# Two layers mixing head attention, gated long convolutions and routed top-two experts

A Trainium2 kernel in raw Bass, and a series of changes to it. Each change is traced through the code, then its result is given.

The kernel writes one program per engine, and semaphores alone order the engines against each other. Layer 0 handles 64 token tiles as 32 pairs: per step `b` the tensor engine projects pair `b + 2` and transposes heads, the scalar engine evacuates PSUM and takes exponentials, and the vector engine forms `scores`, `weighted` values and `add_heads`. Pairs live in four `qkv` slots and two slots each of `prod` and `S`; below `OWN` = 11 the vector engine forms the query-key products itself, and from pair 11 on Pool does. From step `T_FIRST` = 10 each step also runs up to three of the 71 expert tiles through `rows_X`, `hidden`, `gelus`, `expert_out` and `expert_evac`, and Pool scatters their outputs. Layer 1 then projects, convolves and gates, with experts routed again.

## The inputs

The reference program's inputs, by name, type and shape:

~~~text
L0_attn_x: float32 [32, 256, 128]
L0_attn_Wq: float32 [128, 128]
L0_attn_bq: float32 [128]
L0_attn_Wdown: float32 [128, 32]
L0_attn_bdown: float32 [32]
L0_attn_Wup: float32 [32, 256]
L0_attn_bup: float32 [256]
L0_attn_Wout: float32 [128, 128]
L0_attn_bout: float32 [128]
L0_ffn_W_gate: float32 [128, 8]
L0_ffn_W_in: float32 [8, 128, 512]
L0_ffn_b_in: float32 [8, 512]
L0_ffn_W_out: float32 [8, 512, 128]
L0_ffn_b_out: float32 [8, 128]
L1_attn_W_in: float32 [128, 384]
L1_attn_b_in: float32 [384]
L1_attn_k0: float32 [1, 128, 128]
L1_attn_k1: float32 [1, 128, 128]
L1_attn_gamma: float32 [128]
L1_attn_beta: float32 [128]
L1_attn_W_out: float32 [128, 128]
L1_attn_b_out: float32 [128]
L1_ffn_gate_w: float32 [8, 128]
L1_ffn_w1: float32 [8, 128, 512]
L1_ffn_b1: float32 [8, 512]
L1_ffn_w2: float32 [8, 512, 128]
L1_ffn_b2: float32 [8, 128]
~~~

## The kernel

This version passes the check below. Parts that the changes do not touch are left out, as marked.

~~~python
import concourse.bass as bass
from concourse import mybir
from contextlib import ExitStack
P = 128
BATCH, TIME, D = 32, 256, 128
BLKS = TIME // P
NT = BATCH * BLKS
H, DH = 16, 8
LAT = 32
E, HID = 8, 512
MK = HID // P
FT = 256
FR = FT // P
NF = 2 * NT * P // FT + E - 1
NFL = NF
DR = D + 1
FILL = 8
NFILL = -(-NF * FT // (FILL * P))
TOKS = NT * P
TAPS = 128
SCALE = float(DH) ** -0.5
EPS = 1e-5
BIG = 3.0e38
C_ID, C_TRI, C_R8, C_THR, C_IOTA = 0, P, 2 * P, 2 * P + E, 2 * P + E + NT * P // FT
C_M1 = C_IOTA + NFL
C_M2 = C_M1 + 1
C_END = C_M2 + 1
NTHR = NT * P // FT
W_Q, W_G0, W_O0, W_IN1, W_G1, W_O1, W_GAM, W_BET, W_END = 0, 128, 136, 264, 648, 656, 784, 785, 786
R_BQ, R_BUP, R_BO0, R_BIN1, R_BO1, R_END = 0, 128, 384, 512, 896, 1024
B_QKV, B_O0, B_O1, B_IN1, B_END = 0, 3 * D, 4 * D, 5 * D, 8 * D
WCAT = HID + MK * D + MK
NPAIR = NT // 2
NG = NT // 4
OWN = 11
T_FIRST = 10
PER_STEP = 3
def tiles_of(b):
    f0 = PER_STEP * (b - T_FIRST)
    return [f for f in range(max(f0, 0), min(f0 + PER_STEP, NF))] if b >= T_FIRST else []
LAST_STEP = max(NPAIR + 2, T_FIRST + (NF - 1) // PER_STEP)
def mixed_layers(nc, x, consts, w128, w32, rows, moe0, bout0, moe1, bout1, kpad0, kpad1, out):
    fp32, bf16, i32, u32 = mybir.dt.float32, mybir.dt.bfloat16, mybir.dt.int32, mybir.dt.uint32
    ALU, ACT, AX = mybir.AluOpType, mybir.ActivationFunctionType, mybir.AxisListType
    ds = bass.ds
    ctx = ExitStack()
    with ctx:
        def sb(name, shape, dt=fp32):
            return ctx.enter_context(nc.sbuf_tensor(name, shape, dt))
        def sem(name):
            return ctx.enter_context(nc.semaphore(name))
        def dram(name, shape, dt=fp32):
            return nc.dram_tensor(name, shape, dt, kind="Internal").ap()
# ... lines 54 to 58 left out
        X = sb("X", [P, NT, D])
        XN = sb("XN", [P, NT, DR])
        BG = sb("BG", [P, 16384])
        FF = sb("FF", [P, 8736])
        TPB = sb("TPB", [P, 4104])
# ... lines 64 to 97 left out
        S = BG[:, 13312:14336].rearrange("p (s n) -> p s n", s=2)
# ... lines 99 to 101 left out
        O = BG[:, 14432:14688]
        On = BG[:, 14688:15456].rearrange("p (s n) -> p s n", s=3)
        OT = BG[:, 15456:15712]
# ... lines 105 to 110 left out
        V = BG[:, 0:8192]
        X1 = BG[:, 8192:16384]
        R = X1.rearrange("p (j d) -> p j d", d=D)
# ... lines 114 to 128 left out
        brow = TPB[0:3, 1024:1024 + B_END]
        qkv = TPB[:, 0:3072].rearrange("p (s t n) -> p s t n", s=4, t=2)
        pat = TPB[:, 3072:3072 + FILL * DR]
        patr = pat.rearrange("p (r d) -> p r d", r=FILL)
        tp = [a.rearrange("p (c n) -> p c n", c=8) for a in (TPB[:, 0:2048], TPB[:, 2048:4096], FF[:, 5664:7712])]
        ps = [ctx.enter_context(nc.psum_tensor(f"ps{i}", [P, 512], fp32)) for i in range(8)]
        psH = ps[0:4]
        psT, psY, psQ, psA = ps[4:8]
        psC = [psQ, psA]
        s_x = [sem(f"x_loaded{i}") for i in range(4)]
        s_cst = sem("weights_loaded")
        s_w3 = sem("kv_weights_loaded")
        s_set = sem("setup_done")
        s_wps = sem("fused_weights_psum")
        s_bps = sem("bias_psum")
        s_brow = sem("bias_rows_ready")
        s_b3 = sem("bias_parts_ready")
        s_pst = sem("pool_part_step")
        s_pat = sem("fill_pattern_ready")
# ... lines 148 to 171 left out
        s_gelu = sem("hidden_ready")
        s_Y = sem("expert_out_psum")
        s_yev = sem("expert_out_ready")
        s_ysc = [sem(f"expert_out_scattered{i}") for i in range(4)]
        s_yl = [sem(f"token_outputs_loaded{i}") for i in range(4)]
        s_xp = [sem(f"xp_loaded{i}") for i in range(4)]
        s_qps = sem("qkv_psum")
        s_qkv = sem("qkv_ready")
        s_pp = sem("pool_product_halves")
        s_sub = sem("scores_ready")
        s_exp = sem("probs_ready")
        s_pv = sem("values_weighted")
        s_on = sem("heads_ready")
        s_ot = sem("heads_transposed")
        s_otsb = sem("headsT_ready")
        s_ao = sem("attention_out_psum")
        s_xup = sem("attention_added")
        s_scaled = sem("expert_outputs_scaled")
        s_comb = sem("combined")
# ... lines 191 to 213 left out
        YW = 8 * 2 * D
        def wait(eng, s, n):
            if n > 0:
                eng.wait_ge(s, n)
        def qk_product(eng, b, t, h0=0, n=H):
            q = qkv[:, b % 4, t, h0 * DH:(h0 + n) * DH].rearrange("p (h e) -> p h e", h=n)
            k = qkv[:, b % 4, t, D:2 * D].rearrange("p (g e) -> p g e", g=H)
            o = t * 2048 + h0 * D
            return eng.tensor_tensor(
                prod[:, b % 2, o:o + n * D].rearrange("p (h g e) -> p h g e", h=n, g=H),
                q[:, :, None, :].to_broadcast([P, n, H, DH]), k[:, None, :, :].to_broadcast([P, n, H, DH]), ALU.mult)
        @block.sync
        def _(sp):
# ... lines 227 to 230 left out
            def fill(layer, c):
                sp.dma_start(fill_v[layer][c, :, :], pat).then_inc(s_zf[layer], 16)
            def load_xp(m):
                wait(sp, s_qps, 2 * (m - 4) + 2)
                sp.dma_start(xp[:, m % 4, :], xt_pairs[m // 2, m % 2, :, :]).then_inc(s_xp[m % 4], 16)
            sp.wait_ge(s_pat, 1)
# ... lines 237 to 249 left out
            def load_rows(layer, f):
                G = layer * NF + f
                sp.dma_start(xs[:, G % 4, :, :].rearrange("p r n -> p (r n)"), sx_v[layer][f, :, :])\
                    .then_inc(s_xs[G % 4], 16)
            def load_weights(layer, f):
                G = layer * NF + f
                e = sp.value_load(eid[0:1, f:f + 1], min_val=0, max_val=E - 1)
                sp.dma_start(wc[:, G % 4, :], moe[layer][ds(e, 1), :, :].rearrange("a p n -> p (a n)"))\
                    .then_inc(s_w[G % 4], 16)
                sp.dma_start(bo[0:3, G % 4, :], bo3_d[layer][:, ds(e * D, D)]).then_inc(s_w[G % 4], 16)
            def first_tiles(layer):
                sp.wait_ge(s_route, layer + 1)
                for f in range(4):
                    load_weights(layer, f)
                sp.wait_ge(s_sc, 16 * 2 * NT * (layer + 1))
                for f in range(4):
                    load_rows(layer, f)
            def tile_ahead(layer, f):
                sp.wait_ge(s_yev, layer * NF + f - 3)
                load_rows(layer, f)
                load_weights(layer, f)
            def load_outputs(layer):
# ... lines 272 to 274 left out
                for i in range(8):
                    if layer == 0 and i == 0:
                        sp.wait_ge(s_sub, NPAIR)
                    if layer == 1 and i == 0:
                        sp.wait_ge(s_cev, 32)
                    wait(sp, s_comb, 8 * layer + i - 3 if i >= 4 else 0)
                    sp.dma_start(Yr[layer][:, i % 4, :, :].rearrange("p c n -> p (c n)"),
                                 y_v[layer][:, i * YW:(i + 1) * YW]).then_inc(s_yl[i % 4], 16)
# ... lines 283 to 298 left out
            def conv_matrices(cv):
                for n in range(D // 8):
                    N = 16 * cv + n
                    wait(sp, s_cmm, N - 2)
                    if N == 2:
                        sp.wait_ge(s_pps, NT)
                    src = bass.AP(kpad[cv].tensor, n * (8 * 3 * TAPS) + cv, [[1, P], [3 * TAPS, 8], [1, 2 * P]])
                    sp.dma_start(tp[N % 3], src).then_inc(s_tp[N % 3], 16)
# ... lines 307 to 327 left out
        def _(pool):
            psteps = [0]
            def plink(ins):
                psteps[0] += 1
                ins.then_inc(s_pst, 1)
                pool.wait_ge(s_pst, psteps[0])
            def in_three_parts(dst, src, n):
                m1 = cst[0:3, C_M1:C_M1 + 1].to_broadcast([3, n])
                m2 = cst[0:3, C_M2:C_M2 + 1].to_broadcast([3, n])
                plink(pool.tensor_copy(partb[:, 0:n], src))
                plink(pool.tensor_tensor(parts[:, 0:n], partb[:, 0:n], m1, ALU.mult))
                plink(pool.tensor_tensor(part[:, 0:n], parts[:, 0:n], src, ALU.add))
                plink(pool.tensor_copy(partb[:, 0:n], part[:, 0:n]))
                plink(pool.tensor_tensor(parts[:, 0:n], partb[:, 0:n], m2, ALU.mult))
                plink(pool.tensor_tensor(part[:, 0:n], parts[:, 0:n], part[:, 0:n], ALU.add))
                plink(pool.tensor_copy(dst, part[:, 0:n]))
# ... lines 344 to 358 left out
            def scatter(layer):
                pool.wait_ge(s_rows, layer + 1)
                pool.wait_ge(s_zf[layer], 16 * NFILL)
                for k in range(2):
                    wait(pool, s_sc, 16 * NT * (2 * layer + k))
                    plink(pool.tensor_copy(XN[:, :, D].bitcast(u32), tags[:, k, :]))
                    for j in range(NT):
                        pool.indirect_dma_start(
                            sorted_x[layer], bass.IndirectOffsetOnAxis(ap=idx[:, k, j:j + 1], axis=0),
                            XN[:, j, :], None).then_inc(s_sc, 16)
            def scatter_outputs(layer, f):
                G = layer * NF + f
                pool.wait_ge(s_yev, G + 1)
                for r in range(FR):
                    pool.indirect_dma_start(
                        y_d[layer], bass.IndirectOffsetOnAxis(ap=yidx[:, G % 4, r:r + 1], axis=0),
                        ys[:, G % 4, r * D:(r + 1) * D], None).then_inc(s_ysc[G % 4], 16)
            scatter(0)
            for b in range(OWN - 1, LAST_STEP + 1):
                late = [f - 3 for f in tiles_of(b) if f >= 3]
                if b + 1 < NPAIR:
                    pool.wait_ge(s_qkv, 2 * (b + 1) + 2)
                    pool.wait_ge(s_on, b - 1)
                    qk_product(pool, b + 1, 0).then_inc(s_pp, 1)
                for f in late[:2]:
                    scatter_outputs(0, f)
                if b + 1 < NPAIR:
                    pool.wait_ge(s_pv, b)
                    qk_product(pool, b + 1, 1).then_inc(s_pp, 1)
                for f in late[2:]:
                    scatter_outputs(0, f)
            for f in range(NF - 3, NF):
# ... lines 391 to 395 left out
        def _(act):
# ... lines 397 to 400 left out
            for layer in range(2):
                act.dma_start(boutf[:, layer, :], bout_d[layer].rearrange("(a e) d -> a (e d)", a=1)
                              .to_broadcast([3, E * D])).then_inc(s_bf, 16)
            def copy_xT(layer, g):
                G = layer * NG + g
                act.wait_ge(s_tr, G + 1)
                wait(act, s_gate, G - 1)
                if layer == 0:
                    wait(act, s_xtst[g % 2], 16 * (g // 2))
                act.copy(xT[:, g % 2, :], psH[g % 2][:, :]).then_inc(s_xt, 1)
            def std_dev(n, src, j0, j1):
                act.wait_ge(s_var, n)
                act.activation(sdev[:, j0:j1], src[:, j0:j1], ACT.Sqrt).then_inc(s_rstd, 1)
            def rows_T(layer, f):
                G = layer * NF + f
                act.wait_ge(s_XT, G + 1)
                wait(act, s_H, 2 * (G - 2) + 2)
                act.copy(xsT[:, G % 2, :], psT[:, 0:FT]).then_inc(s_xsT, 1)
            def gelus(layer, f):
                G = layer * NF + f
                wait(act, s_Y, G - 1)
                for m in range(MK):
                    if m % 2 == 0:
                        act.wait_ge(s_H, 2 * G + 1 + m // 2)
                    g = act.activation(hT[:, G % 2, m, :], psH[2 * (G % 2) + m // 2][:, (m % 2) * FT:(m % 2 + 1) * FT],
                                       ACT.Gelu, bias=wc[:, G % 4, HID + MK * D + m:HID + MK * D + m + 1])
                g.then_inc(s_gelu, 1)
            def expert_evac(layer, f):
                G = layer * NF + f
                act.wait_ge(s_Y, G + 1)
                wait(act, s_ysc[G % 4], 32 * (G // 4))
                act.copy(yidx[:, G % 4, :], xs[:, G % 4, :, D].bitcast(u32))
                act.copy(ys[:, G % 4, :], psY[:, 0:FT]).then_inc(s_yev, 1)
            def evac_qkv(m, t, bank=psQ):
                act.wait_ge(s_qps, 2 * m + t + 1)
                if t == 0:
                    wait(act, s_pv, m - 3)
                act.copy(qkv[:, m % 4, t, :], bank[:, 0:3 * D]).then_inc(s_qkv, 1)
            def pair_heads(b):
                act.wait_ge(s_ot, b + 1)
                wait(act, s_ao, b)
                act.copy(OT, psQ[:, 0:256]).then_inc(s_otsb, 1)
            def pair_exp(b):
                act.wait_ge(s_sub, b + 1)
                act.activation(S[:, b % 2, :], S[:, b % 2, :], ACT.Exp, scale=SCALE).then_inc(s_exp, 1)
            def scale_experts(layer, i):
                act.wait_ge(s_yl[i % 4], 16 * (2 * layer + i // 4 + 1))
                for c in range(8):
                    y1 = Yr[layer][:, i % 4, c, 0:D]
                    t = act.activation(y1, y1, ACT.Copy, scale=wt[:, 0, 8 * i + c:8 * i + c + 1])
                t.then_inc(s_scaled, 1)
            std_dev(1, var, 0, NT // 2)
            std_dev(2, var, NT // 2, NT)
            for g in range(NG):
                copy_xT(0, g)
            for m in range(2):
                for t in range(2):
                    evac_qkv(m, t, psT)
            pair_exp(0)
            act.wait_ge(s_rin, 1)
            act.activation(best[:, 4, :], best[:, 4, :], ACT.Exp).then_inc(s_ex, 1)
            for b in range(LAST_STEP + 1):
                tiles = tiles_of(b)
                if b == T_FIRST:
                    rows_T(0, 0)
                    rows_T(0, 1)
                for c in range(max(len(tiles), 3)):
                    if c < len(tiles):
                        gelus(0, tiles[c])
                    if c == 0 and 3 <= b < NPAIR + 3:
                        pair_heads(b - 3)
                    if c < len(tiles) and tiles[c] > 0:
                        expert_evac(0, tiles[c] - 1)
                    if c in (1, 2) and b + 2 < NPAIR:
                        evac_qkv(b + 2, c - 1)
                    if c < len(tiles) and tiles[c] + 2 < NF:
                        rows_T(0, tiles[c] + 2)
                    if c < len(tiles) and tiles[c] == NF - 1:
                        expert_evac(0, NF - 1)
                    if c == 2 and 1 <= b < NPAIR:
                        pair_exp(b)
            for q in range(4):
                scale_experts(0, 2 * q)
                scale_experts(0, 2 * q + 1)
                if q > 0:
                    for g in range(4 * q - 4, 4 * q):
                        copy_xT(1, g)
                std_dev(3 + q, var, 16 * q, 16 * q + 16)
            std_dev(7, tmp, 0, NT)
            for g in range(12, 16):
                copy_xT(1, g)
            def affine(g):
                s = g % 2
                act.wait_ge(s_htr, g + 1)
                wait(act, s_pps, 4 * (g - 2) + 4)
                if g < 2:
                    act.wait_ge(s_gate, 2 * NG)
                aff = dict(scale=w1s[:, W_GAM:W_GAM + 1], bias=w1s[:, W_BET:W_BET + 1])
                act.activation(xT[:, s, :], psH[s][:, :], ACT.Identity, **aff)
                act.activation(xTr[:, s, :].rearrange("p (k n) -> p k n", k=4),
                               psH[s][:, :].rearrange("p (k n) -> p k n", k=4)[:, :, ::-1],
                               ACT.Identity, **aff).then_inc(s_hT, 1)
            affine(0)
            for g in range(NG):
# ... lines 505 to 511 left out
                for j in range(4 * g, 4 * g + 4):
                    act.wait_ge(s_pps, j + 1)
                    act.copy(VX1j[:, j, :], psH[2 + j % 2][:, 0:2 * D])
                    act.copy(X2j[:, j, :], psH[2 + j % 2][:, 2 * D:3 * D]).then_inc(s_pev, 1)
            rows_T(1, 0)
            rows_T(1, 1)
# ... lines 518 to 524 left out
            def collect(g):
                wait(act, s_ctr, g - 1)
                act.copy(xg[:, g % 2, :].rearrange("p (j d) -> p j d", j=4), Vj[:, 4 * g:4 * g + 4, :])\
                    .then_inc(s_cg, 1)
            def out_T(g):
                act.wait_ge(s_ctr, g + 1)
                wait(act, s_ops, g - 1)
                act.copy(xT[:, g % 2, :], psH[g % 2][:, :]).then_inc(s_cT, 1)
            act.wait_ge(s_cev, 32)
            collect(0)
# ... lines 535 to 541 left out
        def _(pe):
            pe.wait_ge(s_cst, 48)
            pe.wait_ge(s_w3, 16)
            pe.wait_ge(s_set, 1)
            pe.matmul(psT[:, 0:2 * D], w3s[:, 0:P], w3s[:, P:P + 2 * D], start=True, stop=True).then_inc(s_wps, 1)
            one = ones[0:1, :]
            pe.matmul(psY[:, 0:D], one, rws[:, R_BQ:R_BQ + D], start=True, stop=True)
# ... lines 549 to 551 left out
            pe.matmul(psH[2][:, D:2 * D], one, rws[:, R_BO1:R_BO1 + D], start=True, stop=True)
            pe.matmul(psH[3][:, 0:3 * D], one, rws[:, R_BIN1:R_BIN1 + 3 * D], start=True, stop=True).then_inc(s_bps, 1)
            def transposes_and_gates(layer, wg):
                if layer == 1:
                    pe.wait_ge(s_xup, NPAIR)
                    pe.wait_ge(s_qkv, 2 * NPAIR)
                def gates(g):
                    pe.wait_ge(s_xt, NG * layer + g + 1)
                    for k in range(4):
                        j = 4 * g + k
                        bank, c0 = (psQ, j * E) if j < 48 else (psA, (j - 48) * E)
                        n = min(P, 512 - c0)
                        t = pe.matmul(bank[:, c0:c0 + n], xT[:, g % 2, k * P:(k + 1) * P],
                                      w1s[:, wg:wg + n], start=True, stop=True)
                    t.then_inc(s_gate, 1)
                for g in range(NG):
                    pe.wait_ge(s_xn, NG * layer + g + 1)
                    wait(pe, s_xt, NG * layer + g - 1)
                    for k in range(4):
                        t = pe.transpose(psH[g % 2][:, k * P:(k + 1) * P], XN[:, 4 * g + k, 0:D], ident)
                    t.then_inc(s_tr, 1)
                    if g > 0:
                        gates(g - 1)
                gates(NG - 1)
            def route_counts(layer):
                pe.wait_ge(s_rank, layer + 1)
                if layer == 1:
                    pe.wait_ge(s_yev, NF)
                pe.matmul(psY[:, 0:E], tri, small[:, 0, :], start=True, stop=True)
                pe.matmul(psY[:, E:2 * E], ones[:, :], small[:, 0, :], start=True, stop=True).then_inc(s_tot, 1)
            def rows_X(layer, f):
                G = layer * NF + f
                pe.wait_ge(s_xs[G % 4], 16 * (G // 4 + 1))
                wait(pe, s_xsT, G)
                for r in range(FR):
                    t = pe.transpose(psT[:, r * P:(r + 1) * P], xs[:, G % 4, r, 0:D], ident)
                t.then_inc(s_XT, 1)
            def hidden(layer, f):
                G = layer * NF + f
                pe.wait_ge(s_w[G % 4], 32 * (G // 4 + 1))
                pe.wait_ge(s_xsT, G + 1)
                wait(pe, s_gelu, G - 1)
                for m in range(MK):
                    t = pe.matmul(psH[2 * (G % 2) + m // 2][:, (m % 2) * FT:(m % 2 + 1) * FT],
                                  wc[:, G % 4, m * P:(m + 1) * P], xsT[:, G % 2, :], start=True, stop=True)
                    if m % 2 == 1:
                        t.then_inc(s_H, 1)
            def expert_out(layer, f):
                G = layer * NF + f
                pe.wait_ge(s_gelu, G + 1)
                wait(pe, s_yev, G)
                pe.matmul(psY[:, 0:FT].rearrange("p (r d) -> p r d", r=FR), ones3[:, :],
                          bo[:, G % 4, None, :].to_broadcast([P, FR, D]), start=True, stop=False)
                for r in range(FR):
                    for m in range(MK):
                        t = pe.matmul(psY[:, r * P:(r + 1) * P], hT[:, G % 2, m, r * P:(r + 1) * P],
                                      wc[:, G % 4, HID + m * D:HID + (m + 1) * D],
                                      start=False, stop=(r == FR - 1 and m == MK - 1))
                t.then_inc(s_Y, 1)
            def heads_T(b):
                pe.wait_ge(s_on, b + 1)
                pe.wait_ge(s_qkv, 2 * min(b + 5, NPAIR))
                wait(pe, s_otsb, b)
                for t in range(2):
                    i = pe.transpose(psQ[:, t * P:(t + 1) * P], On[:, b % 3, t * P:(t + 1) * P], ident)
                i.then_inc(s_ot, 1)
            def heads_out(b):
                pe.wait_ge(s_otsb, b + 1)
                wait(pe, s_xup, b)
                pe.matmul(psA[:, 0:256].rearrange("p (t d) -> p t d", t=2), ones3[:, :],
                          b3[:, None, B_O0:B_O0 + D].to_broadcast([P, 2, D]), start=True, stop=False)
                for t in range(2):
                    i = pe.matmul(psA[:, t * P:(t + 1) * P], OT[:, t * P:(t + 1) * P],
                                  w1s[:, W_O0:W_O0 + D], start=False, stop=(t == 1))
                i.then_inc(s_ao, 1)
            def qkv_tile(m, t, bank=psQ):
                if t == 0:
                    pe.wait_ge(s_xp[m % 4], 16 * (m // 4 + 1))
                wait(pe, s_qkv, 2 * m + t)
                wait(pe, s_otsb, m - 4)
                pe.matmul(bank[:, 0:3 * D], ones3[:, :], b3[:, B_QKV:B_QKV + 3 * D], start=True, stop=False)
                pe.matmul(bank[:, 0:3 * D], xp[:, m % 4, t * P:(t + 1) * P], wqkv[:, :], start=False, stop=True)\
                    .then_inc(s_qps, 1)
            transposes_and_gates(0, W_G0)
            pe.wait_ge(s_set, 2)
            pe.wait_ge(s_b3, 1)
            for m in range(2):
                for t in range(2):
                    qkv_tile(m, t, psT)
            route_counts(0)
            pe.wait_ge(s_route, 1)
            for b in range(LAST_STEP + 1):
                tiles = tiles_of(b)
                if b == T_FIRST:
                    rows_X(0, 0)
                for c in range(max(len(tiles), 3)):
                    if c < len(tiles) and tiles[c] + 1 < NF:
                        rows_X(0, tiles[c] + 1)
                    if c == 0 and 3 <= b < NPAIR + 3:
                        heads_T(b - 3)
                    if c < len(tiles):
                        hidden(0, tiles[c])
                    if c in (1, 2) and b + 2 < NPAIR:
                        qkv_tile(b + 2, c - 1)
                    if c == 1 and 3 <= b < NPAIR + 3:
                        heads_out(b - 3)
                    if c < len(tiles) and tiles[c] > 0:
                        expert_out(0, tiles[c] - 1)
                    if c < len(tiles) and tiles[c] == NF - 1:
                        expert_out(0, NF - 1)
            transposes_and_gates(1, W_G1)
            def hn_T(g):
                pe.wait_ge(s_hg, g + 1)
                wait(pe, s_hT, g - 1)
                for k in range(4):
                    t = pe.transpose(psH[g % 2][:, k * P:(k + 1) * P], xg[:, g % 2, k * P:(k + 1) * P], ident)
                t.then_inc(s_htr, 1)
            def project(g):
                pe.wait_ge(s_hT, g + 1)
                for k in range(4):
                    wait(pe, s_pev, 4 * g + k - 1)
                    bank = psH[2 + k % 2]
                    pe.matmul(bank[:, 0:3 * D], ones3[:, :], b3[:, B_IN1:B_IN1 + 3 * D], start=True, stop=False)
                    for q, src in ((0, xT), (2, xT), (1, xTr)):
                        t = pe.matmul(bank[:, q * D:(q + 1) * D], src[:, g % 2, k * P:(k + 1) * P],
                                      w1s[:, W_IN1 + q * D:W_IN1 + (q + 1) * D], start=False, stop=(q == 1))
                    t.then_inc(s_pps, 1)
# ... lines 679 to 686 left out
            def convolution(cv):
                diag = P if cv == 0 else 0
                for n in range(D // 8):
                    N = 16 * cv + n
                    pe.wait_ge(s_tp[N % 3], 16 * (N // 3 + 1))
                    wait(pe, s_cev, N - 1)
                    for k in range(8):
                        col, bank = 512 * n + 64 * k, psC[n % 2]
# ... lines 695 to 713 left out
            def out_tiles_T(g):
                pe.wait_ge(s_cg, g + 1)
                wait(pe, s_cT, g - 1)
                for k in range(4):
                    t = pe.transpose(psH[g % 2][:, k * P:(k + 1) * P], xg[:, g % 2, k * P:(k + 1) * P], ident)
                t.then_inc(s_ctr, 1)
            def out_project(g):
                pe.wait_ge(s_cT, g + 1)
                wait(pe, s_oev, g - 1)
                bank = psH[2 + g % 2]
                pe.matmul(bank[:, :].rearrange("p (k d) -> p k d", k=4), ones3[:, :],
                          b3[:, None, B_O1:B_O1 + D].to_broadcast([P, 4, D]), start=True, stop=False)
                for k in range(4):
                    t = pe.matmul(bank[:, k * P:(k + 1) * P], xT[:, g % 2, k * P:(k + 1) * P],
                                  w1s[:, W_O1:W_O1 + D], start=False, stop=(k == 3))
                t.then_inc(s_ops, 1)
# ... lines 730 to 735 left out
        def _(dve):
            steps = [0]
            def mark(ins):
                steps[0] += 1
                ins.then_inc(s_v, 1)
                return steps[0]
            def link(ins):
                dve.wait_ge(s_v, mark(ins))
            def stats_of(src, j0, j1, loads=False):
                for j in range(j0, j1):
                    if loads and j % 16 == 0:
                        dve.wait_ge(s_x[j // 16], 16)
                    t = dve.bn_stats(stats[:, j, :], src[:, j, :])
                link(t)
            def variance(j0, j1):
# ... lines 751 to 758 left out
                link(dve.scalar_tensor_tensor(out=rv, in0=rv, scalar=1.0 / D, in1=tm, op0=ALU.mult, op1=ALU.add))
                dve.tensor_scalar(vr, rv, 1.0, EPS, ALU.mult, ALU.add).then_inc(s_var, 1)
            def inverse_root(dst, src, n, j0, j1):
                ds_, sr, tm, sd = (a[:, j0:j1] for a in (dst, src, tmp, sdev))
                dve.wait_ge(s_var, n)
                dve.wait_ge(s_rstd, n)
                link(dve.reciprocal(ds_, sd))
                return ds_, sr, tm
            def newton(r, v, t):
                link(dve.tensor_tensor(t, r, r, ALU.mult))
                link(dve.tensor_tensor(t, t, v, ALU.mult))
                link(dve.tensor_scalar(t, t, -0.5, 1.5, ALU.mult, ALU.add))
                link(dve.tensor_tensor(r, r, t, ALU.mult))
            def normalise(j0, j1):
                for j in range(j0, j1):
                    t = dve.tensor_scalar(XN[:, j, 0:D], X[:, j, :], mean[:, j:j + 1], rstd[:, j:j + 1],
                                          ALU.subtract, ALU.mult)
                    if j % 4 == 3:
                        t.then_inc(s_xn, 1)
# ... lines 778 to 780 left out
            def bt(ap, n):
                return ap[:, :, None].to_broadcast([P, NT, n])
            def be(ap):
                return ap[:, None, :].to_broadcast([P, NT, E])
            def route_scores(layer):
                dve.wait_ge(s_gate, NG * (layer + 1))
                dst = rt_L if layer == 0 else rt_X
                dve.tensor_copy(dst[:, 0:48, :], psQ[:, 0:48 * E].rearrange("p (j e) -> p j e", e=E))
                link(dve.tensor_copy(dst[:, 48:NT, :], psA[:, 0:16 * E].rearrange("p (j e) -> p j e", e=E)))
                if layer == 1:
                    link(dve.tensor_reduce(m1, rt_X, AX.X, ALU.max))
                    link(dve.tensor_tensor(rt_X, rt_X, bt(m1, E), ALU.subtract))
                    dve.sem_inc(s_rin, 1)
            def route_softmax():
                dve.wait_ge(s_ex, 2)
                link(dve.tensor_reduce(m1, rt_X, AX.X, ALU.add))
                link(dve.reciprocal(m2, m1))
                link(dve.tensor_tensor(rt_L, rt_X, bt(m2, E), ALU.mult))
            def route_best(n):
                m, k, oh = ((m1, k1, oh1), (m2, k2, oh2))[n]
                link(dve.tensor_reduce(m, rt_L, AX.X, ALU.max))
                link(dve.tensor_tensor(t0, rt_L, bt(m, E), ALU.is_equal))
                link(dve.tensor_tensor(t0, t0, be(rank8), ALU.mult))
                link(dve.tensor_reduce(k, t0, AX.X, ALU.max))
                link(dve.tensor_tensor(oh, be(rank8), bt(k, E), ALU.is_equal))
                if n == 0:
                    link(dve.tensor_scalar(t1, oh, BIG, None, ALU.mult))
                    link(dve.tensor_tensor(rt_L, rt_L, t1, ALU.subtract))
            def route_weights(layer):
                if layer == 0:
                    link(dve.tensor_tensor(ta, m2, m1, ALU.subtract))
                    dve.sem_inc(s_rin, 1)
                    dve.wait_ge(s_ex, 1)
                    link(dve.tensor_scalar(tb, ta, 1.0, None, ALU.add))
                    link(dve.reciprocal(wt[:, 0, :], tb))
                    link(dve.tensor_tensor(wt[:, 1, :], ta, wt[:, 0, :], ALU.mult))
                else:
                    link(dve.tensor_tensor(ta, m1, m2, ALU.add))
                    link(dve.tensor_scalar(ta, ta, 1e-9, None, ALU.add))
                    link(dve.reciprocal(tb, ta))
                    dve.tensor_tensor(wt[:, 0, :], m1, tb, ALU.mult)
                    link(dve.tensor_tensor(wt[:, 1, :], m2, tb, ALU.mult))
            def route_ranks():
                link(dve.tensor_tensor(Mk, oh1, oh2, ALU.add))
                for e in range(E):
                    sc = dve.tensor_tensor_scan(C[:, :, e], ones[:, 0:NT], Mk[:, :, e], 0.0, ALU.mult, ALU.add)
                link(sc)
                dve.tensor_copy(small[:, 0, :], C[:, NT - 1, :]).then_inc(s_rank, 1)
            def route_offsets(layer):
                dve.wait_ge(s_tot, layer + 1)
                link(dve.tensor_copy(small[:, 1:3, :].rearrange("p a e -> p (a e)"), psY[:, 0:2 * E]))
                cmp = rcmp[:, 0:E * NTHR].rearrange("p (e q) -> p e q", e=E)
                link(dve.tensor_tensor(cmp, tot[:, :, None].to_broadcast([P, E, NTHR]),
                                       thr[:, None, :].to_broadcast([P, E, NTHR]), ALU.is_gt))
                link(dve.tensor_reduce(nt, cmp, AX.X, ALU.add))
                link(dve.tensor_tensor_scan(end, ones[:, 0:E], nt, 0.0, ALU.mult, ALU.add))
                link(dve.tensor_tensor(off, end, nt, ALU.subtract))
                link(dve.tensor_scalar(off, off, float(FT), -1.0, ALU.mult, ALU.add))
                link(dve.tensor_tensor(off, off, base, ALU.add))
                link(dve.tensor_tensor(C, C, be(off), ALU.add))
            def route_rows():
                for k, oh in ((0, oh1), (1, oh2)):
                    link(dve.tensor_tensor(t0, C, oh, ALU.mult))
                    link(dve.tensor_reduce(ta, t0, AX.X, ALU.add))
                    link(dve.tensor_copy(idx[:, k, :], ta))
                dve.sem_inc(s_rows, 1)
                ecmp = rcmp[:, 0:NFL * E].rearrange("p (f e) -> p f e", e=E)
                link(dve.tensor_tensor(ecmp, iota[:, :, None].to_broadcast([P, NFL, E]),
                                       end[:, None, :].to_broadcast([P, NFL, E]), ALU.is_ge))
                ef = rt_L.rearrange("p j e -> p (j e)")[:, 0:NFL]
                link(dve.tensor_reduce(ef, ecmp, AX.X, ALU.add))
                dve.tensor_scalar(eid[:, :], ef, float(E - 1), None, ALU.min).then_inc(s_route, 1)
            def own_product(b):
                dve.wait_ge(s_qkv, 2 * b + 2)
                for t in range(2):
                    for h0 in (0, H // 2):
                        i = qk_product(dve, b, t, h0, H // 2)
                link(i)
            def scores(b):
                if b < OWN:
                    own_product(b)
                else:
                    dve.wait_ge(s_pp, 2 * (b - OWN) + 2)
                S3 = S[:, b % 2, :].rearrange("p (n g) -> p n g", g=H)
                link(dve.tensor_reduce(S[:, b % 2, :], prod[:, b % 2, :].rearrange("p (n d) -> p n d", d=DH),
                                       AX.X, ALU.add))
                link(dve.tensor_reduce(Mx, S3, AX.X, ALU.max))
                dve.tensor_tensor(S3, S3, Mx[:, :, None].to_broadcast([P, 2 * H, H]), ALU.subtract).then_inc(s_sub, 1)
            def add_heads(b):
                dve.wait_ge(s_ao, b + 1)
                xv = X[:, 2 * b:2 * b + 2, :].rearrange("p a d -> p (a d)")
                dve.tensor_tensor(xv, xv, psA[:, 0:256], ALU.add).then_inc(s_xup, 1)
            def weighted(b):
                dve.wait_ge(s_exp, b + 1)
                summed = mark(dve.tensor_reduce(Sm, S[:, b % 2, :].rearrange("p (n g) -> p n g", g=H), AX.X, ALU.add))
                for t in range(2):
                    v = qkv[:, b % 4, t, 2 * D:3 * D].rearrange("p (e g) -> p e g", e=DH)
                    for h0 in (0, H // 2):
                        n, o, so = H // 2, t * 2048 + h0 * D, t * 256 + h0 * H
                        i = dve.tensor_tensor(
                            prodv[:, o:o + n * D].rearrange("p (h e g) -> p h e g", h=n, e=DH),
                            S[:, b % 2, so:so + n * H].rearrange("p (h g) -> p h g", h=n)[:, :, None, :]
                            .to_broadcast([P, n, DH, H]),
                            v[:, None, :, :].to_broadcast([P, n, DH, H]), ALU.mult)
                i.then_inc(s_pv, 1)
                dve.wait_ge(s_v, summed)
                inverted = mark(dve.reciprocal(Rc, Sm))
                dve.wait_ge(s_pv, b + 1)
                reduced = mark(dve.tensor_reduce(O, prodv.rearrange("p (n g) -> p n g", g=H), AX.X, ALU.add))
                dve.wait_ge(s_v, max(inverted, reduced))
                wait(dve, s_ot, b - 2)
                dve.tensor_tensor(On[:, b % 3, :].rearrange("p (n e) -> p n e", e=DH), O.rearrange("p (n e) -> p n e", e=DH),
                                  Rc[:, :, None].to_broadcast([P, 2 * H, DH]), ALU.mult).then_inc(s_on, 1)
            def combine(layer, dst, i):
                dve.wait_ge(s_yl[i % 4], 16 * (2 * layer + i // 4 + 1))
# ... lines 896 to 902 left out
                dv = dst[:, 8 * i:8 * i + 8, :]
                dve.tensor_tensor(dv, dv, y[:, :, 0:D], ALU.add).then_inc(s_comb, 1)
                dve.wait_ge(s_comb, 8 * layer + i + 1)
            dve.memset(ones[:, :], 1.0)
# ... lines 907 to 910 left out
            dve.wait_ge(s_w3, 16)
            dve.tensor_copy(bdn[:, :], w3s[:, P + 2 * D:P + 2 * D + 1].to_broadcast([LAT, P])).then_inc(s_set, 1)
            half = NT // 2
            stats_of(X, 0, half, loads=True)
# ... lines 915 to 917 left out
            def kv_columns(dst, src):
                kv = src.rearrange("p (g e) -> p g e", g=H)
                dve.tensor_copy(dst[:, D:2 * D].rearrange("p (g e) -> p g e", g=H), kv[:, :, 0:DH])
                dve.tensor_copy(dst[:, 2 * D:3 * D].rearrange("p (e g) -> p g e", e=DH), kv[:, :, DH:2 * DH])
            kv_columns(wqkv, psT[:, 0:2 * D])
            dve.wait_ge(s_bps, 1)
            dve.tensor_copy(brow[:, 0:D], psY[0:3, 0:D])
            kv_columns(brow, psY[0:3, D:3 * D])
            dve.tensor_copy(brow[:, B_O0:B_O0 + 2 * D], psH[2][0:3, 0:2 * D])
            link(dve.tensor_copy(brow[:, B_IN1:B_IN1 + 3 * D], psH[3][0:3, 0:3 * D]))
            dve.sem_inc(s_brow, 1)
            dve.sem_inc(s_set, 1)
            stats_of(X, half, NT, loads=True)
            variance(half, NT)
            for n in range(2):
                newton(*inverse_root(rstd, var, n + 1, n * half, (n + 1) * half))
                normalise(n * half, (n + 1) * half)
            scores(0)
            route_scores(0)
            route_best(0)
            route_best(1)
            route_ranks()
            route_offsets(0)
            route_rows()
            route_weights(0)
            dve.wait_ge(s_bo3st, 32)
            for b in range(1, NPAIR + 1):
                if b < NPAIR:
                    scores(b)
                weighted(b - 1)
                if b >= 3:
                    add_heads(b - 3)
            for b in range(NPAIR - 2, NPAIR):
                add_heads(b)
            dve.wait_ge(s_xup, NPAIR)
            for q in range(4):
                for i in (2 * q, 2 * q + 1):
                    combine(0, X, i)
                stats_of(X, 16 * q, 16 * q + 16)
# ... lines 957 to 964 left out
            def hn_group(g):
                wait(dve, s_htr, g - 1)
                for k in range(4):
                    j = 4 * g + k
                    t = dve.tensor_scalar(xg[:, g % 2, k * D:(k + 1) * D], XN[:, j, 0:D], rhn[:, j:j + 1], None, ALU.mult)
                t.then_inc(s_hg, 1)
# ... lines 971 to 977 left out
            def conv_gate(cv, n, gate):
                dve.wait_ge(s_cmm, 16 * cv + n + 1)
                sl = slice(512 * n, 512 * n + 512)
                dve.tensor_tensor(V[:, sl], psC[n % 2][:, :], gate[:, sl], ALU.mult).then_inc(s_cev, 1)
# ... lines 982 to 991 left out
            def block_out(g):
                dve.wait_ge(s_ops, g + 1)
                rv = R[:, 4 * g:4 * g + 4, :].rearrange("p a d -> p (a d)")
                dve.tensor_tensor(rv, rv, psH[2 + g % 2][:, :], ALU.add).then_inc(s_oev, 1)
            for i in range(8):
                block_out(2 * i)
# ... lines 998 to 1000 left out
def kernel(**inputs):
# ... lines 1002 to 1006 left out
    consts = _np.concatenate([
        _np.eye(P), _np.triu(_np.ones((P, P)), 1), _np.tile(_np.arange(E, 0, -1), (P, 1)),
        _np.tile(FT * _np.arange(NTHR), (P, 1)), _np.tile(_np.arange(NFL), (P, 1)),
        -1.0 * (_np.arange(P)[:, None] >= [[1, 2]])], 1).astype(_np.float32)
    def experts(w_in, b_in, w_out):
        return _np.concatenate([w_in, w_out.reshape(E, MK, P, D).transpose(0, 2, 1, 3).reshape(E, P, MK * D),
                                b_in.reshape(E, MK, P).transpose(0, 2, 1)], 2)
    def padded(k):
        return _np.pad(k, ((0, 0), (TAPS, TAPS)))
# ... lines 1016 to 1033 left out
    args = [nc.dram_tensor(k, v.shape, _mybir.dt.from_np(v.dtype), kind="ExternalInput").ap()
            for k, v in arrays.items()]
    out = nc.dram_tensor("out_0", (BATCH, TIME, D), _mybir.dt.float32, kind="ExternalOutput").ap()
# ... lines 1037 to 1039 left out
~~~

## The check

Each version is built for the chip and then run in the instruction-level simulator with its race detector on. The run must end, and the outputs must be finite and agree with the reference within bounds. A version can fail by a data race (a PSUM bank conflict among them), a semaphore race, a deadlock, NaN or inf, wrong values, a read of memory that it has not written, or a refusal by the build. The simulator fills memory that was never written with NaN and refuses most reads of bytes that still belong to an earlier tile.

## Change 1, to the kernel above

~~~diff
--- before.py
+++ after.py
@@ -178,6 +178,10 @@
         s_qps = sem("qkv_psum")
         s_qkv = sem("qkv_ready")
         s_pp = sem("pool_product_halves")
+        s_own = sem("vector_products_ready")
+        s_S = sem("scores_psum")
+        s_pvp = sem("value_products_ready")
+        s_O = sem("heads_psum")
         s_sub = sem("scores_ready")
         s_exp = sem("probs_ready")
         s_pv = sem("values_weighted")
@@ -378,7 +382,7 @@
                 late = [f - 3 for f in tiles_of(b) if f >= 3]
                 if b + 1 < NPAIR:
                     pool.wait_ge(s_qkv, 2 * (b + 1) + 2)
-                    pool.wait_ge(s_on, b - 1)
+                    pool.wait_ge(s_pv, b - 1)
                     qk_product(pool, b + 1, 0).then_inc(s_pp, 1)
                 for f in late[:2]:
                     scatter_outputs(0, f)
~~~

The change allocates four semaphores that nothing yet uses, and makes Pool's first-half `qk_product` wait on `s_pv` at `b - 1` instead of `s_on` at `b - 1`. Two things are to be checked: whether `scores(b - 1)` has finished reading the half of `prod` being overwritten once `s_pv` reaches that count, and whether nothing `weighted(b - 2)` does after its `s_pv` increment touches the bytes Pool writes.

Pool's first half goes to `prod[:, (b + 1) % 2, 0:2048]`, the slot that `scores(b - 1)` reads. That read is a `tensor_reduce` inside `link`, so the vector engine waits on `s_v` until it has completed. Its loop then runs `weighted(b - 2)`, whose `i.then_inc(s_pv, 1)` brings `s_pv` to `b - 1`. For the first Pool product, b = 10, the count 9 comes from `weighted(8)`, which follows `scores(9)`, the reader of slot 1. The half is free at that count.

After the increment `weighted(b - 2)` inverts `Sm` into `Rc`, reduces `prodv` into `O`, and writes `On`. None of these names `prod`. The kernel as printed already lets Pool's first half of pair `b + 1` run beside `weighted(b - 1)`, which writes all of `prodv`, so that half and `prodv` have to lie apart for it to be correct.

`weighted` raises `s_pv` before `s_on`, so the new wait is met no later than the old one. No engine waits on the four new semaphores.

Verdict: it passes the check.

Result: the version passed the check.

## Change 2, to the kernel above

This one passes the check and is taken as given; a later change starts from it.

~~~diff
--- before.py
+++ after.py
@@ -135,6 +135,7 @@
         psH = ps[0:4]
         psT, psY, psQ, psA = ps[4:8]
         psC = [psQ, psA]
+        psS = [psH[2], psH[3]]
         s_x = [sem(f"x_loaded{i}") for i in range(4)]
         s_cst = sem("weights_loaded")
         s_w3 = sem("kv_weights_loaded")
@@ -178,6 +179,8 @@
         s_qps = sem("qkv_psum")
         s_qkv = sem("qkv_ready")
         s_pp = sem("pool_product_halves")
+        s_own = sem("vector_products_ready")
+        s_S = sem("scores_psum")
         s_sub = sem("scores_ready")
         s_exp = sem("probs_ready")
         s_pv = sem("values_weighted")
~~~

## Change 3, to the kernel above

~~~diff
--- before.py
+++ after.py
@@ -591,6 +591,8 @@
                 pe.wait_ge(s_w[G % 4], 32 * (G // 4 + 1))
                 pe.wait_ge(s_xsT, G + 1)
                 wait(pe, s_gelu, G - 1)
+                if G == 1:
+                    pe.wait_ge(s_sub, OWN)
                 for m in range(MK):
                     t = pe.matmul(psH[2 * (G % 2) + m // 2][:, (m % 2) * FT:(m % 2 + 1) * FT],
                                   wc[:, G % 4, m * P:(m + 1) * P], xsT[:, G % 2, :], start=True, stop=True)
~~~

The change makes the tensor engine wait, before the matmuls of `hidden(0, 1)`, until `s_sub` has reached `OWN`. Two things are to be checked: whether everything the vector engine needs to finish `scores(OWN - 1)` is issued ahead of `hidden(0, 1)` in the tensor engine's order, and whether the scalar engine can supply its share of that work without first passing `gelus(0, 1)`.

`s_sub` rises only in `scores`, and `scores(10)` brings it to 11. `G == 1` holds only for tile 1 of layer 0, at step 10, `c` = 1. Ahead of it the tensor engine has issued `qkv_tile` for pairs 0 to 11, `heads_T` 0 to 7 and `heads_out` 0 to 6. `scores(10)` needs `s_qkv` at 22, which is pairs 0 to 10. Before it the vector engine runs `weighted(8)`, which needs `s_ot` at 6, and `add_heads(6)`, which needs `s_ao` at 7 from `heads_out(6)` in step 9. All of this stands ahead of the new wait. Pair 10 is below `OWN`, so Pool's `s_pp` is not involved.

Before `gelus(0, 1)` the scalar engine's order holds `evac_qkv` through pair 11, `pair_exp` through 9 and `pair_heads` through 7. `weighted(8)` waits for `pair_exp(8)`, and `heads_out(6)` needs `pair_heads(6)`. In step 10, `gelus(0, 0)` and `pair_heads(7)` depend on `hidden(0, 0)` and `heads_T(7)`, both issued before the wait. Nothing that `scores(10)` needs lies behind `gelus(0, 1)`.

Verdict: it passes the check.

Result: the version passed the check.

## Change 4, on top of change 2

This one passes the check and is taken as given; later changes start from it.

~~~diff
--- before.py
+++ after.py
@@ -459,7 +459,6 @@
             for m in range(2):
                 for t in range(2):
                     evac_qkv(m, t, psT)
-            pair_exp(0)
             act.wait_ge(s_rin, 1)
             act.activation(best[:, 4, :], best[:, 4, :], ACT.Exp).then_inc(s_ex, 1)
             for b in range(LAST_STEP + 1):
@@ -480,7 +479,7 @@
                         rows_T(0, tiles[c] + 2)
                     if c < len(tiles) and tiles[c] == NF - 1:
                         expert_evac(0, NF - 1)
-                    if c == 2 and 1 <= b < NPAIR:
+                    if c == 2 and b < NPAIR:
                         pair_exp(b)
             for q in range(4):
                 scale_experts(0, 2 * q)
@@ -578,10 +577,8 @@
                 gates(NG - 1)
             def route_counts(layer):
                 pe.wait_ge(s_rank, layer + 1)
-                if layer == 1:
-                    pe.wait_ge(s_yev, NF)
-                pe.matmul(psY[:, 0:E], tri, small[:, 0, :], start=True, stop=True)
-                pe.matmul(psY[:, E:2 * E], ones[:, :], small[:, 0, :], start=True, stop=True).then_inc(s_tot, 1)
+                pe.matmul(psA[:, 0:E], tri, small[:, 0, :], start=True, stop=True)
+                pe.matmul(psA[:, E:2 * E], ones[:, :], small[:, 0, :], start=True, stop=True).then_inc(s_tot, 1)
             def rows_X(layer, f):
                 G = layer * NF + f
                 pe.wait_ge(s_xs[G % 4], 16 * (G // 4 + 1))
@@ -594,6 +591,8 @@
                 pe.wait_ge(s_w[G % 4], 32 * (G // 4 + 1))
                 pe.wait_ge(s_xsT, G + 1)
                 wait(pe, s_gelu, G - 1)
+                if G == 1:
+                    pe.wait_ge(s_sub, OWN)
                 for m in range(MK):
                     t = pe.matmul(psH[2 * (G % 2) + m // 2][:, (m % 2) * FT:(m % 2 + 1) * FT],
                                   wc[:, G % 4, m * P:(m + 1) * P], xsT[:, G % 2, :], start=True, stop=True)
@@ -627,6 +626,13 @@
                     i = pe.matmul(psA[:, t * P:(t + 1) * P], OT[:, t * P:(t + 1) * P],
                                   w1s[:, W_O0:W_O0 + D], start=False, stop=(t == 1))
                 i.then_inc(s_ao, 1)
+            def sum_products(b):
+                pe.wait_ge(s_own, b + 1)
+                wait(pe, s_sub, b - 1)
+                pr = prod[:, b % 2, :].rearrange("p (n e) -> p e n", e=DH)
+                for e in range(DH):
+                    t = pe.matmul(psS[b % 2][:, :], ident, pr[:, e, :], start=(e == 0), stop=(e == DH - 1))
+                t.then_inc(s_S, 1)
             def qkv_tile(m, t, bank=psQ):
                 if t == 0:
                     pe.wait_ge(s_xp[m % 4], 16 * (m // 4 + 1))
@@ -642,6 +648,7 @@
                 for t in range(2):
                     qkv_tile(m, t, psT)
             route_counts(0)
+            sum_products(0)
             pe.wait_ge(s_route, 1)
             for b in range(LAST_STEP + 1):
                 tiles = tiles_of(b)
@@ -658,6 +665,8 @@
                         qkv_tile(b + 2, c - 1)
                     if c == 1 and 3 <= b < NPAIR + 3:
                         heads_out(b - 3)
+                    if c == 2 and b + 1 < OWN:
+                        sum_products(b + 1)
                     if c < len(tiles) and tiles[c] > 0:
                         expert_out(0, tiles[c] - 1)
                     if c < len(tiles) and tiles[c] == NF - 1:
@@ -831,7 +840,7 @@
                 dve.tensor_copy(small[:, 0, :], C[:, NT - 1, :]).then_inc(s_rank, 1)
             def route_offsets(layer):
                 dve.wait_ge(s_tot, layer + 1)
-                link(dve.tensor_copy(small[:, 1:3, :].rearrange("p a e -> p (a e)"), psY[:, 0:2 * E]))
+                link(dve.tensor_copy(small[:, 1:3, :].rearrange("p a e -> p (a e)"), psA[:, 0:2 * E]))
                 cmp = rcmp[:, 0:E * NTHR].rearrange("p (e q) -> p e q", e=E)
                 link(dve.tensor_tensor(cmp, tot[:, :, None].to_broadcast([P, E, NTHR]),
                                        thr[:, None, :].to_broadcast([P, E, NTHR]), ALU.is_gt))
@@ -858,17 +867,20 @@
                 for t in range(2):
                     for h0 in (0, H // 2):
                         i = qk_product(dve, b, t, h0, H // 2)
-                link(i)
+                i.then_inc(s_own, 1)
             def scores(b):
+                S3 = S[:, b % 2, :].rearrange("p (n g) -> p n g", g=H)
                 if b < OWN:
-                    own_product(b)
+                    dve.wait_ge(s_S, b + 1)
+                    raw = psS[b % 2][:, :].rearrange("p (n g) -> p n g", g=H)
                 else:
                     dve.wait_ge(s_pp, 2 * (b - OWN) + 2)
-                S3 = S[:, b % 2, :].rearrange("p (n g) -> p n g", g=H)
-                link(dve.tensor_reduce(S[:, b % 2, :], prod[:, b % 2, :].rearrange("p (n d) -> p n d", d=DH),
-                                       AX.X, ALU.add))
-                link(dve.tensor_reduce(Mx, S3, AX.X, ALU.max))
-                dve.tensor_tensor(S3, S3, Mx[:, :, None].to_broadcast([P, 2 * H, H]), ALU.subtract).then_inc(s_sub, 1)
+                    link(dve.tensor_reduce(S[:, b % 2, :], prod[:, b % 2, :].rearrange("p (n d) -> p n d", d=DH),
+                                           AX.X, ALU.add))
+                    raw = S3
+                wait(dve, s_sub, b)
+                link(dve.tensor_reduce(Mx, raw, AX.X, ALU.max))
+                dve.tensor_tensor(S3, raw, Mx[:, :, None].to_broadcast([P, 2 * H, H]), ALU.subtract).then_inc(s_sub, 1)
             def add_heads(b):
                 dve.wait_ge(s_ao, b + 1)
                 xv = X[:, 2 * b:2 * b + 2, :].rearrange("p a d -> p (a d)")
@@ -935,7 +947,7 @@
             for n in range(2):
                 newton(*inverse_root(rstd, var, n + 1, n * half, (n + 1) * half))
                 normalise(n * half, (n + 1) * half)
-            scores(0)
+            own_product(0)
             route_scores(0)
             route_best(0)
             route_best(1)
@@ -944,10 +956,13 @@
             route_rows()
             route_weights(0)
             dve.wait_ge(s_bo3st, 32)
-            for b in range(1, NPAIR + 1):
+            for b in range(NPAIR + 1):
+                if b + 1 < OWN:
+                    own_product(b + 1)
                 if b < NPAIR:
                     scores(b)
-                weighted(b - 1)
+                if b >= 1:
+                    weighted(b - 1)
                 if b >= 3:
                     add_heads(b - 3)
             for b in range(NPAIR - 2, NPAIR):
~~~

## Change 5, on top of change 4

~~~diff
--- before.py
+++ after.py
@@ -32,13 +32,12 @@
 WCAT = HID + MK * D + MK
 NPAIR = NT // 2
 NG = NT // 4
-OWN = 11
-T_FIRST = 10
-PER_STEP = 3
+OWN = 13
+T_FIRST = 12
 def tiles_of(b):
-    f0 = PER_STEP * (b - T_FIRST)
-    return [f for f in range(max(f0, 0), min(f0 + PER_STEP, NF))] if b >= T_FIRST else []
-LAST_STEP = max(NPAIR + 2, T_FIRST + (NF - 1) // PER_STEP)
+    f0, f1 = (7 * (b - T_FIRST + i) // 2 for i in range(2))
+    return [f for f in range(max(f0, 0), min(f1, NF))]
+LAST_STEP = max(NPAIR + 2, T_FIRST + 2 * NF // 7)
 def mixed_layers(nc, x, consts, w128, w32, rows, moe0, bout0, moe1, bout1, kpad0, kpad1, out):
     fp32, bf16, i32, u32 = mybir.dt.float32, mybir.dt.bfloat16, mybir.dt.int32, mybir.dt.uint32
     ALU, ACT, AX = mybir.AluOpType, mybir.ActivationFunctionType, mybir.AxisListType
@@ -135,7 +134,7 @@
         psH = ps[0:4]
         psT, psY, psQ, psA = ps[4:8]
         psC = [psQ, psA]
-        psS = [psH[2], psH[3]]
+        psS = [psT, psY]
         s_x = [sem(f"x_loaded{i}") for i in range(4)]
         s_cst = sem("weights_loaded")
         s_w3 = sem("kv_weights_loaded")
@@ -458,7 +457,8 @@
                 copy_xT(0, g)
             for m in range(2):
                 for t in range(2):
-                    evac_qkv(m, t, psT)
+                    evac_qkv(m, t, psH[2])
+            pair_exp(0)
             act.wait_ge(s_rin, 1)
             act.activation(best[:, 4, :], best[:, 4, :], ACT.Exp).then_inc(s_ex, 1)
             for b in range(LAST_STEP + 1):
@@ -479,7 +479,7 @@
                         rows_T(0, tiles[c] + 2)
                     if c < len(tiles) and tiles[c] == NF - 1:
                         expert_evac(0, NF - 1)
-                    if c == 2 and b < NPAIR:
+                    if c == 2 and 1 <= b < NPAIR:
                         pair_exp(b)
             for q in range(4):
                 scale_experts(0, 2 * q)
@@ -591,8 +591,6 @@
                 pe.wait_ge(s_w[G % 4], 32 * (G // 4 + 1))
                 pe.wait_ge(s_xsT, G + 1)
                 wait(pe, s_gelu, G - 1)
-                if G == 1:
-                    pe.wait_ge(s_sub, OWN)
                 for m in range(MK):
                     t = pe.matmul(psH[2 * (G % 2) + m // 2][:, (m % 2) * FT:(m % 2 + 1) * FT],
                                   wc[:, G % 4, m * P:(m + 1) * P], xsT[:, G % 2, :], start=True, stop=True)
@@ -646,7 +644,7 @@
             pe.wait_ge(s_b3, 1)
             for m in range(2):
                 for t in range(2):
-                    qkv_tile(m, t, psT)
+                    qkv_tile(m, t, psH[2])
             route_counts(0)
             sum_products(0)
             pe.wait_ge(s_route, 1)
@@ -878,7 +876,6 @@
                     link(dve.tensor_reduce(S[:, b % 2, :], prod[:, b % 2, :].rearrange("p (n d) -> p n d", d=DH),
                                            AX.X, ALU.add))
                     raw = S3
-                wait(dve, s_sub, b)
                 link(dve.tensor_reduce(Mx, raw, AX.X, ALU.max))
                 dve.tensor_tensor(S3, raw, Mx[:, :, None].to_broadcast([P, 2 * H, H]), ALU.subtract).then_inc(s_sub, 1)
             def add_heads(b):
~~~

The change starts the expert tiles at step 12 at seven per two steps, moves `psS` to `psT` and `psY`, puts `pair_exp(0)` before the `s_rin` wait, and drops two `s_sub` waits. Two things are to be checked: whether `scores` has finished reading `psT` and `psY` before `rows_X` and `expert_out` write them, and whether `pair_exp(0)` and `route_weights(0)` can both get past their waits.

With `OWN` = 13, `sum_products(12)` fills `psS[0]`, now `psT`, at the end of tensor step 11. Step 12 opens with `rows_X(0, 0)`, which writes `psT[:, 0:256]` after waiting for `s_xs[0]` only, since `wait(pe, s_xsT, 0)` emits nothing. No printed line holds it until `scores(12)` has read `psT`: that is a fault. `psY` is safe: `expert_out(0, 0)` needs `gelus(0, 0)`, which the scalar engine reaches after `pair_exp(11)` has waited for `scores(11)`. The `psT` fault belongs to step 12, and the second place stops the kernel at pair 0.

After four `evac_qkv` calls the scalar engine enters `pair_exp(0)` and waits for `s_sub` at 1. Only `scores` raises `s_sub`, and `scores(0)` sits in the vector loop behind `route_weights(0)`. There the vector engine raises `s_rin` and then executes `dve.wait_ge(s_ex, 1)`. The increment of `s_ex` is on the `best` exponential, queued behind `pair_exp(0)`. `s_sub` stays 0 because `s_ex` is 0, and `s_ex` stays 0 because `s_sub` is 0: the two engines deadlock.

Verdict: it deadlocks.

Result: the version deadlocked.

~~~text
DeadlockException: Deadlock detected!
simulate(): machine quiescent with 52 timeline(s) still parked — deadlock:
  core 0 I-125: parked on SemWait { wait: SyncWait { sync_type: semaphore, id: 160, ant_name: Some("qkv_psum"), wait_mode: sem_ge_imm, wait_value: Some(6), wait_reg: None }, receive_overhead_ns: 0 }
  core 0 I-13870: parked on SemWait { wait: SyncWait { sync_type: semaphore, id: 127, ant_name: Some("gate_exp"), wait_mode: sem_ge_imm, wait_value: Some(1), wait_reg: None }, receive_overhead_ns: 7 }
  core 0 I-13872: parked on DeviceAcquire { device: Engine { engine: DVE, component: WAIT_STAGE }, role: OTHER, parts: DeviceParts { mask: 65535, mode: 0 } }
  core 0 I-13874: parked on DeviceAcquire { device: Engine { engine: DVE, component: WAIT_STAGE }, role: OTHER, parts: DeviceParts { mask: 65535, mode: 0 } }
[cut]
~~~

## Change 6, on top of change 4

~~~diff
--- before.py
+++ after.py
@@ -438,7 +438,12 @@
                 act.wait_ge(s_qps, 2 * m + t + 1)
                 if t == 0:
                     wait(act, s_pv, m - 3)
-                act.copy(qkv[:, m % 4, t, :], bank[:, 0:3 * D]).then_inc(s_qkv, 1)
+                if m < OWN:
+                    act.copy(qkv[:, m % 4, t, 0:2 * D].rearrange("p (a e h) -> p a e h", a=2, e=DH),
+                             bank[:, 0:2 * D].rearrange("p (a h e) -> p a e h", a=2, e=DH))
+                    act.copy(qkv[:, m % 4, t, 2 * D:3 * D], bank[:, 2 * D:3 * D]).then_inc(s_qkv, 1)
+                else:
+                    act.copy(qkv[:, m % 4, t, :], bank[:, 0:3 * D]).then_inc(s_qkv, 1)
             def pair_heads(b):
                 act.wait_ge(s_ot, b + 1)
                 wait(act, s_ao, b)
@@ -629,9 +634,10 @@
             def sum_products(b):
                 pe.wait_ge(s_own, b + 1)
                 wait(pe, s_sub, b - 1)
-                pr = prod[:, b % 2, :].rearrange("p (n e) -> p e n", e=DH)
+                pr = prod[:, b % 2, :].rearrange("p (t e n) -> p e t n", t=2, e=DH)
                 for e in range(DH):
-                    t = pe.matmul(psS[b % 2][:, :], ident, pr[:, e, :], start=(e == 0), stop=(e == DH - 1))
+                    t = pe.matmul(psS[b % 2][:, :].rearrange("p (t n) -> p t n", t=2), ident, pr[:, e, :, :],
+                                  start=(e == 0), stop=(e == DH - 1))
                 t.then_inc(s_S, 1)
             def qkv_tile(m, t, bank=psQ):
                 if t == 0:
@@ -864,9 +870,16 @@
                 dve.tensor_scalar(eid[:, :], ef, float(E - 1), None, ALU.min).then_inc(s_route, 1)
             def own_product(b):
                 dve.wait_ge(s_qkv, 2 * b + 2)
+                n = DH // 2
                 for t in range(2):
-                    for h0 in (0, H // 2):
-                        i = qk_product(dve, b, t, h0, H // 2)
+                    for e0 in (0, n):
+                        q = qkv[:, b % 4, t, e0 * H:(e0 + n) * H].rearrange("p (e h) -> p e h", e=n)
+                        k = qkv[:, b % 4, t, D + e0 * H:D + (e0 + n) * H].rearrange("p (e g) -> p e g", e=n)
+                        o = t * 2048 + e0 * H * H
+                        i = dve.tensor_tensor(
+                            prod[:, b % 2, o:o + n * H * H].rearrange("p (e h g) -> p e h g", e=n, h=H),
+                            q[:, :, :, None].to_broadcast([P, n, H, H]), k[:, :, None, :].to_broadcast([P, n, H, H]),
+                            ALU.mult)
                 i.then_inc(s_own, 1)
             def scores(b):
                 S3 = S[:, b % 2, :].rearrange("p (n g) -> p n g", g=H)
~~~

The change stores queries and keys of pairs below `OWN` with the head dimension outermost, and makes `own_product` and `sum_products` use the matching order. Two things are to be checked: whether the sums reach `psS` in the tile, head, head order that `scores` reads, and whether each `qkv` slot is written in the layout its reader, `own_product` or Pool's `qk_product`, expects, with `s_qkv` covering both copies.

`own_product` views queries as (e h) and keys as (e g) and writes `prod` at `t * 2048 + e0 * H * H` in (e h g) order, so a product lies at 2048t + 256e + 16h + g. `sum_products` splits the slot as `"p (t e n) -> p e t n"` with n = 256 and adds the eight e-planes into `psS` viewed as (t n). Each sum lands at 256t + 16h + g, and `scores` reads the bank as (n g) with g = 16, n = 16t + h. The order agrees.

For m below 11 `evac_qkv` stores query and key columns at 16e + h, taken from bank columns 8h + e. The query and key columns of those pairs are read by `own_product`, which runs for pairs 0 to 10. Pool's first `qk_product` is pair 11, where the plain copy keeps (h e). Columns `2 * D:3 * D` keep their order in both branches, as `weighted` needs. `s_qkv` rises once per (m, t), on the second copy; the Trainium skill's "PSUM — Partial Sum Buffer" page calls the scalar queue strict FIFO with updates firing on completion, so the count covers both copies.

Verdict: it passes the check.

Result: the version passed the check.

## Change 7, on top of change 4

~~~diff
--- before.py
+++ after.py
@@ -32,13 +32,12 @@
 WCAT = HID + MK * D + MK
 NPAIR = NT // 2
 NG = NT // 4
-OWN = 11
-T_FIRST = 10
-PER_STEP = 3
+OWN = 13
+T_FIRST = 12
 def tiles_of(b):
-    f0 = PER_STEP * (b - T_FIRST)
-    return [f for f in range(max(f0, 0), min(f0 + PER_STEP, NF))] if b >= T_FIRST else []
-LAST_STEP = max(NPAIR + 2, T_FIRST + (NF - 1) // PER_STEP)
+    f0, f1 = (7 * (b - T_FIRST + i) // 2 for i in range(2))
+    return [f for f in range(max(f0, 0), min(f1, NF))]
+LAST_STEP = max(NPAIR + 2, T_FIRST + 2 * NF // 7)
 def mixed_layers(nc, x, consts, w128, w32, rows, moe0, bout0, moe1, bout1, kpad0, kpad1, out):
     fp32, bf16, i32, u32 = mybir.dt.float32, mybir.dt.bfloat16, mybir.dt.int32, mybir.dt.uint32
     ALU, ACT, AX = mybir.AluOpType, mybir.ActivationFunctionType, mybir.AxisListType
@@ -438,7 +437,12 @@
                 act.wait_ge(s_qps, 2 * m + t + 1)
                 if t == 0:
                     wait(act, s_pv, m - 3)
-                act.copy(qkv[:, m % 4, t, :], bank[:, 0:3 * D]).then_inc(s_qkv, 1)
+                if m < OWN:
+                    act.copy(qkv[:, m % 4, t, 0:2 * D].rearrange("p (a e h) -> p a e h", a=2, e=DH),
+                             bank[:, 0:2 * D].rearrange("p (a h e) -> p a e h", a=2, e=DH))
+                    act.copy(qkv[:, m % 4, t, 2 * D:3 * D], bank[:, 2 * D:3 * D]).then_inc(s_qkv, 1)
+                else:
+                    act.copy(qkv[:, m % 4, t, :], bank[:, 0:3 * D]).then_inc(s_qkv, 1)
             def pair_heads(b):
                 act.wait_ge(s_ot, b + 1)
                 wait(act, s_ao, b)
@@ -629,9 +633,10 @@
             def sum_products(b):
                 pe.wait_ge(s_own, b + 1)
                 wait(pe, s_sub, b - 1)
-                pr = prod[:, b % 2, :].rearrange("p (n e) -> p e n", e=DH)
+                pr = prod[:, b % 2, :].rearrange("p (t e n) -> p e t n", t=2, e=DH)
                 for e in range(DH):
-                    t = pe.matmul(psS[b % 2][:, :], ident, pr[:, e, :], start=(e == 0), stop=(e == DH - 1))
+                    t = pe.matmul(psS[b % 2][:, :].rearrange("p (t n) -> p t n", t=2), ident, pr[:, e, :, :],
+                                  start=(e == 0), stop=(e == DH - 1))
                 t.then_inc(s_S, 1)
             def qkv_tile(m, t, bank=psQ):
                 if t == 0:
@@ -864,9 +869,16 @@
                 dve.tensor_scalar(eid[:, :], ef, float(E - 1), None, ALU.min).then_inc(s_route, 1)
             def own_product(b):
                 dve.wait_ge(s_qkv, 2 * b + 2)
+                n = DH // 2
                 for t in range(2):
-                    for h0 in (0, H // 2):
-                        i = qk_product(dve, b, t, h0, H // 2)
+                    for e0 in (0, n):
+                        q = qkv[:, b % 4, t, e0 * H:(e0 + n) * H].rearrange("p (e h) -> p e h", e=n)
+                        k = qkv[:, b % 4, t, D + e0 * H:D + (e0 + n) * H].rearrange("p (e g) -> p e g", e=n)
+                        o = t * 2048 + e0 * H * H
+                        i = dve.tensor_tensor(
+                            prod[:, b % 2, o:o + n * H * H].rearrange("p (e h g) -> p e h g", e=n, h=H),
+                            q[:, :, :, None].to_broadcast([P, n, H, H]), k[:, :, None, :].to_broadcast([P, n, H, H]),
+                            ALU.mult)
                 i.then_inc(s_own, 1)
             def scores(b):
                 S3 = S[:, b % 2, :].rearrange("p (n g) -> p n g", g=H)
~~~

The change raises `OWN` to 13, runs expert tiles from step 12 at seven per two steps, and lays out vector-engine queries, keys and products with the head dimension outermost. Two things are to be checked: whether `evac_qkv`, `own_product`, `sum_products` and `qk_product` agree on layout on either side of `OWN`, and whether every wait in a four-tile step can be met in each engine's order.

For m below 13 `evac_qkv` stores queries and keys at 16e + h; from 13 on the plain copy keeps 8h + e. `own_product` runs for pairs 0 to 12 and reads (e h) and (e g); Pool starts at b = `OWN` - 1 = 12 with pair 13 and reads (h e). `own_product` writes 2048t + 256e + 16h + g, and `sum_products` adds the eight e-planes into 256t + 16h + g, the order `scores` reads. Value columns are copied unchanged on both sides.

A four-tile step f to f + 3 evacuates f - 1 to f + 2, and each `expert_evac` needs the tile four earlier scattered: f - 5 to f - 2. Pool did f - 5 and f - 4 in the step before, and `late[:2]` is f - 3 and f - 2, evacuated in the scalar step before. `late[2:]` needs evacuations of f - 1 and f, whose `s_ysc` waits are for f - 5 and f - 4. `scores(b)` needs Pool's products of step b - 1, which wait on `weighted(b - 2)`. `hidden(0, 1)` in step 12 waits for `s_sub` at 13, and `sum_products(12)` is issued in step 11. Each of these waits is met by work already issued or free to proceed.

Verdict: it passes the check.

Result: the version passed the check.
